# A change to a kernel

A Trainium2 kernel in raw Bass. Each change is traced through the code before it is run; then its result is given, and at the end why.

## The inputs

The reference program's inputs, by name, type and shape:

~~~text
L0_attn_x: float32 [8, 512, 128]
L0_attn_w_qkv: float32 [128, 384]
L0_attn_w_out: float32 [128, 128]
L0_attn_b_out: float32 [128]
L0_ffn_w_gate: float32 [352, 128]
L0_ffn_w_up: float32 [352, 128]
L0_ffn_w_down: float32 [128, 352]
L1_attn_Wq: float32 [128, 128]
L1_attn_bq: float32 [128]
L1_attn_Wk: float32 [128, 128]
L1_attn_bk: float32 [128]
L1_attn_Wv: float32 [128, 128]
L1_attn_bv: float32 [128]
L1_attn_Wo: float32 [128, 128]
L1_attn_bo: float32 [128]
L1_ffn_Wr1: float32 [128, 32]
L1_ffn_br1: float32 [32]
L1_ffn_Wr2: float32 [32, 8]
L1_ffn_br2: float32 [8]
L1_ffn_Ws1: float32 [128, 512]
L1_ffn_bs1: float32 [512]
L1_ffn_Ws2: float32 [512, 128]
L1_ffn_bs2: float32 [128]
L1_ffn_We1: float32 [8, 128, 512]
L1_ffn_be1: float32 [8, 512]
L1_ffn_We2: float32 [8, 512, 128]
L1_ffn_be2: float32 [8, 128]
~~~

## The kernel

This version passes the check below. Parts that the changes do not touch are left out, as marked.

~~~python
import concourse.bass as bass
from concourse import mybir
from concourse.alu_op_type import AluOpType as ALU
from contextlib import ExitStack
FP32 = mybir.dt.float32
BF16 = mybir.dt.bfloat16
I32 = mybir.dt.int32
U32 = mybir.dt.uint32
ACT = mybir.ActivationFunctionType
AX = mybir.AxisListType
P = 128
B, T = 8, 512
NT = T // P
# ... lines 14 to 22 left out
E, FE = 8, 512
EC = FE // P
EPS = 1e-5
SCALE = 1.0 / float(HD) ** 0.5
SLOTS = 16
NEX = 2
NMX = 3
# ... lines 30 to 36 stand in the diff
NW = 4
LAST = B - 1
# ... lines 39 to 48 left out
def phase(l, b):
    if l == 0:
        return max(0, 2 * b - 1)
    return 2 * b + 2 if b < LAST else 2 * B - 1
class Banks:
# ... lines 54 to 58 left out
        return self.at(name)
    def at(self, name):
# ... lines 61 to 67 stand in the diff
            return ctx.enter_context(nc.sbuf_tensor(name, shape, dt))
        def sem(name):
            return ctx.enter_context(nc.semaphore(name))
        ident = sb("ident", [P, P])
# ... lines 72 to 81 left out
        w2_sb = sb("w2_sb", [P, EC, P])
        b2_sb = sb("b2_sb", [E + 1, P])
# ... lines 84 to 95 stand in the diff
        veps = [sb("veps0", [P, NT]), sb("veps1", [P, NT])]
        rstd = [sb("rstd0", [P, NT]), sb("rstd1", [P, NT])]
        qk_f = sb("qk_f", [P, 2, T])
        parts = sb("parts", [P, NP, 2, T], BF16)
        vs = [sb("vs0", [P, NT, NH, 2 * VW]), sb("vs1", [P, NT, NH, 2 * VW])]
        qs = [sb("qs0", [P, NH, T], BF16), sb("qs1", [P, NH, T], BF16)]
        ks = [sb("ks0", [P, NH, T], BF16), sb("ks1", [P, NH, T], BF16)]
        qm = [sb("qm0", [P, NH // 4, T], BF16), sb("qm1", [P, NH // 4, T], BF16)]
        km = [sb("km0", [P, NH // 4, T], BF16), sb("km1", [P, NH // 4, T], BF16)]
        nm = [sb("nm0", [P, NT, NH]), sb("nm1", [P, NT, NH])]
        nm_hl = sb("nm_hl", [NH // 2, 2, 2, T], BF16)
        ex = sb("ex", [P, NEX, HG, T])
# ... lines 108 to 121 left out
        hs = sb("hs", [P, EC, T])
        r1_sb = sb("r1_sb", [32, T])
        lg, lsort, le = sb("lg", [P, NT, E]), sb("lsort", [P, NT, E]), sb("le", [P, NT, E])
        lidx, lidxf = sb("lidx", [P, NT, E], U32), sb("lidxf", [P, NT, E])
        gsum, gpair, e2 = sb("gsum", [P, NT]), sb("gpair", [P, NT, 2]), sb("e2", [P, NT])
        tg = sb("tg", [P, B, 2, NT])
        oh = sb("oh", [P, B, 2, NT, E])
# ... lines 129 to 131 left out
        w9T = sb("w9T", [E + 1, T])
        count = sb("count", [P, E])
        place, picked = sb("place", [P, NT, E]), sb("picked", [P, 2, NT, E])
        pos = sb("pos", [P, B, 2, NT])
        pos_i = sb("pos_i", [P, B, 2, NT], I32)
# ... lines 137 to 154 stand in the diff
        acc = ctx.enter_context(nc.psum_tensor("sums", [P, 512], FP32))
        mx = [ctx.enter_context(nc.psum_tensor(f"mx{i}", [P, 2, 512], FP32)) for i in range(NMX)]
        ring, pairs, row_sets = Banks(1), Banks(NMX), Banks(1)
        ring_full, ring_free = sem("ring_full"), sem("ring_free")
        acc_free = sem("acc_free")
        mx_full = [sem(f"mx_full{i}") for i in range(NMX)]
        mx_free = [sem(f"mx_free{i}") for i in range(NMX)]
        weights_in, fp4_in, qkv0_in = sem("weights_in"), sem("fp4_in"), sem("qkv0_in")
        consts_set, vec_set = sem("consts_set"), sem("vec_set")
        fp4_done, ones_set = sem("fp4_done"), sem("ones_set")
        x_in = sem("x_in")
        var_ready = [sem("var_ready0"), sem("var_ready1")]
        rstd_ready = [sem("rstd_ready0"), sem("rstd_ready1")]
        xn_ready = [sem("xn_ready0"), sem("xn_ready1")]
        acc0_ready, macc_ready = sem("acc0_ready"), sem("macc_ready")
        qk_split, p3_ready = sem("qk_split"), sem("p3_ready")
        early_out, late_out = sem("early_out"), sem("late_out")
        max_in = [[sem(f"max_in{l}_{g}") for g in range(4)] for l in range(2)]
        stack_in = [[sem(f"stack_in{l}_{h}") for h in range(2)] for l in range(2)]
        rows_in = [[sem(f"rows_in{l}_{h}") for h in range(2)] for l in range(2)]
        pv_done = sem("pv_done")
        xq_ready, h_ready = sem("xq_ready"), sem("h_ready")
        rounded = sem("rounded")
        xq_scaled, h_scaled, high_ready = sem("xq_scaled"), sem("h_scaled"), sem("high_ready")
# ... lines 179 to 185 stand in the diff
        yb_in, fb_in, result_out = [sem("yb_in0"), sem("yb_in1")], [sem("fb_in0"), sem("fb_in1")], sem("result_out")
        summed = sem("summed")
# ... lines 188 to 190 left out
        def wait(eng, s, value):
            if value > 0:
                eng.wait_ge(s, value)
        def ring_read(eng, name):
            eng.wait_ge(ring_free, ring.at(name)[1] + 1)
# ... lines 196 to 206 left out
        def _(pe):
            def to_ring(name):
                _, before = ring.take(name)
                wait(pe, ring_free, before)
                return ring_bank
            def transpose_tiles(name, src, cols=P):
                bank = to_ring(name)
                for t in range(NT):
                    done = pe.transpose(bank[0:cols, t * P:(t + 1) * P], src(t), ident[:, :])
                done.then_inc(ring_full, 1)
            def product(name, lhsT, rhs, rows=P, width=T):
                bank = to_ring(name)
                pe.matmul(bank[0:rows, 0:width], lhsT, rhs, start=True, stop=True).then_inc(ring_full, 1)
            def token_product(name, src, w, width=P):
# ... lines 221 to 223 left out
                done.then_inc(ring_full, 1)
            def to_pair(name):
                p, before = pairs.take(name)
                wait(pe, mx_free[p], before)
# ... lines 228 to 260 left out
            def ffn_down(b):
# ... lines 262 to 267 left out
                done.then_inc(ring_full, 1)
# ... lines 269 to 310 left out
            def sums_transposed(l, b, t):
# ... lines 312 to 314 left out
                for i in range(4):
                    done = pe.transpose(bank[:, i * P:(i + 1) * P], pv_sb[:, i % 2, (t + i // 2) * P:(t + i // 2 + 1) * P], ident[:, :])
                done.then_inc(ring_full, 1)
            def attention_transposed(l, b):
                ring_read(pe, ("oT", l, b, 2))
                transpose_tiles(("aT", l, b), lambda t: att[:, t, :])
            def attention_out(l, b):
                ring_read(pe, ("aT", l, b))
# ... lines 323 to 329 stand in the diff
            def k1(b):
                product(("k1", b), wk1_sb[:, :], xnT[1][:, :])
# ... lines 332 to 335 left out
            def router_logits(b):
                ring_read(pe, ("r1", b))
# ... lines 338 to 344 left out
            def ranks(b):
# ... lines 346 to 352 left out
                done.then_inc(ring_full, 1)
# ... lines 354 to 356 left out
            def shared_out(b):
                ring_read(pe, ("wT", b))
                pair_read(pe, ("H", b, 1))
                bank = to_ring(("o", b))
                for t in range(NT):
                    for c in range(EC):
                        pe.matmul(bank[:, t * P:(t + 1) * P], hs[:, c, t * P:(t + 1) * P], w2_sb[:, c, :], start=c == 0, stop=False)
# ... lines 364 to 373 stand in the diff
                ring_read(pe, ("T", i))
                bank, full = to_pair(("TH", i))
                for c in range(EC):
                    done = pe.matmul(bank[:, c // 2, c % 2 * TS:(c % 2 + 1) * TS], wbuf[i % NW][:, c * P:(c + 1) * P], xgT[i % 2],
                                     start=True, stop=True)
                done.then_inc(full, 1)
            def tile_out(i):
                pair_read(pe, ("TH", i))
                bank = to_ring(("TO", i))
# ... lines 383 to 386 left out
                done.then_inc(ring_full, 1)
# ... lines 388 to 478 left out
            def turn_a(b):
                for k in range(SLOTS):
# ... lines 481 to 488 left out
                    if b >= 1:
                        maxima(1, b - 1, k)
# ... lines 491 to 498 stand in the diff
                        score_pair(1, b - 1, k, 0)
                    else:
# ... lines 501 to 510 left out
            def tile_step(i):
                if i == 0:
                    tile_in(0)
                if i + 1 < NTILE:
                    tile_in(i + 1)
                if i < NTILE:
                    tile_hidden(i)
                if i >= 1:
                    tile_out(i - 1)
# ... lines 520 to 525 left out
            pe.wait_ge(vec_set, 1)
            for n, (name, a) in enumerate((("wg", 0), ("wu", 3))):
# ... lines 528 to 531 left out
                done.then_inc(ring_full, 1)
# ... lines 533 to 536 left out
            done.then_inc(ring_full, 1)
            quantized_x(0)
            for u in range(SLOTS):
                if u == 2:
                    ring_read(pe, "wd")
# ... lines 542 to 550 left out
            pe.wait_ge(weights_in, 16 * N_WEIGHT_DMAS)
            for b in range(B):
# ... lines 553 to 560 stand in the diff
                score_pair(1, LAST, k, 0)
# ... lines 562 to 570 left out
        def _(act):
            def from_ring(name):
                act.wait_ge(ring_full, ring.at(name)[1] + 1)
# ... lines 574 to 581 left out
            def values0(b):
                bank = from_ring(("v0", b))
                wait(act, pv_done, slot_of(0, b - 1, SLOTS) if b else 0)
                act.copy(vs[0][:, :, :, VW:VW + HD].rearrange("p t h d -> p (t h) d"),
                         bank[:, :].rearrange("p (n d) -> p n d", d=HD)).then_inc(ring_free, 1)
            def qk_out(l, b, m):
                wait(act, p3_ready, phase(l, b))
# ... lines 589 to 596 left out
            def shared_hidden(b, i):
                bank, free = from_pair(("H", b, i))
                if b == 0:
                    act.wait_ge(zero_out, 16 * NZERO)
                c = 2 * i
                act.activation(hs[:, c, :], bank[:, 0, :], ACT.Silu, bias=b1_sb[:, c:c + 1])
                act.activation(hs[:, c + 1, :], bank[:, 1, :], ACT.Silu, bias=b1_sb[:, c + 1:c + 2]).then_inc(free, 1)
            def exponentials(l, b, k, i):
                s = slot_of(l, b, k)
                if i == 0:
                    wait(act, pv_done, s - NEX + 1)
# ... lines 608 to 612 left out
            def max_rows(l, b, half):
                layer, batches = rows_before(l, b)
                wait(act, rows_in[layer][half], batches * N_ROWS)
# ... lines 616 to 622 left out
                act.activation(le[:, :, :], le[:, :, :], ACT.Exp).then_inc(le_ready, 1)
# ... lines 624 to 629 stand in the diff
                    done = act.activation(hm[i % 2][:, c, :], bank[:, c // 2, c % 2 * TS:(c % 2 + 1) * TS], ACT.Silu,
                                          bias=wbuf[i % NW][:, FE + EC * P + c:FE + EC * P + c + 1])
                done.then_inc(free, 1)
# ... lines 633 to 709 left out
            def turn_a(b):
                for k in range(SLOTS):
                    if b <= LAST:
                        exponentials(0, b, k, 0)
                    work_a(b, k, "a")
# ... lines 715 to 722 stand in the diff
                        exponentials(1, b - 1, k, 0)
                    work_b(b, k, "a")
# ... lines 725 to 730 stand in the diff
                    act.dma_start(work[0:n, (a + c) * P:(a + c + 1) * P], w[f:f + n, :]).then_inc(fp4_in, 16)
# ... lines 732 to 735 left out
            act.wait_ge(vec_set, 1)
# ... lines 737 to 747 left out
            for b in range(B):
# ... lines 749 to 756 stand in the diff
                if k == 9:
# ... lines 758 to 763 left out
        def _(dve):
            def from_ring(name):
                dve.wait_ge(ring_full, ring.at(name)[1] + 1)
# ... lines 767 to 771 left out
            def norm_stats(l, b):
                src = x_sb if l == 0 else x1
                if l == 0:
                    dve.wait_ge(x_in, b * 16 + 16)
                wait(dve, xn_ready[l], b)
# ... lines 777 to 783 left out
                dve.tensor_scalar(veps[l][:, :], mv[l][:, :, 1], EPS, None, ALU.add).then_inc(var_ready[l], 1)
            def split_first(l, b):
                s = phase(l, b)
                wait(dve, early_out, s * N_EARLY)
                wait(dve, late_out, s * N_LATE)
# ... lines 789 to 795 left out
            def values1(b):
                bank = from_ring(("v1", b))
                wait(dve, pv_done, slot_of(1, b - 1, SLOTS) if b else 0)
                dve.tensor_tensor(vs[1][:, :, :, VW:VW + HD], bank[:, :].rearrange("p (t h d) -> p t h d", t=NT, d=HD),
                                  bv_sb[:, :].rearrange("p (h d) -> p h d", d=HD).unsqueeze(1).broadcast_to([P, NT, NH, HD]),
                                  ALU.add).then_inc(ring_free, 1)
# ... lines 802 to 830 left out
            def quantize_x(b, step):
                src = xn[0][:, :, :].rearrange("p t c -> p (t c)")
                dst = xq[:, :, :].rearrange("p t c -> p (t c)")
                if step == 0:
                    dve.wait_ge(xn_ready[0], b + 1)
                    wait(dve, ring_full, ring.at(("xqT", b - 1))[1] + 1 if b else 0)
                    wait(dve, xq_ready, b)
                    wait(dve, h_ready, 2 * b)
                    dve.drain()
                    quantize_scales(src, T, qsc[0])
                if step == 1:
                    wait(dve, h_ready, 2 * b)
                    quantize_binades(dst, src, T).then_inc(xq_scaled, 1)
            def quantize_h(b, i, step):
                h = h_sb[:, 2 * i:2 * i + 2, :].rearrange("p t f -> p (t f)")
                if step == 0:
                    wait(dve, xq_ready, b + 1)
                    wait(dve, h_ready, 2 * b + i - 1)
                    dve.drain()
                    quantize_scales(h, 2 * F0, qsc[i])
                if step == 1:
                    wait(dve, h_ready, 2 * b + i)
                    quantize_binades(h, h, 2 * F0).then_inc(h_scaled, 1)
            def ffn_up(b, i):
# ... lines 855 to 857 left out
                dve.tensor_tensor(h, h, bank[:, :, 0:F0], ALU.mult).then_inc(free, 1)
            def ffn_down(b):
# ... lines 860 to 862 left out
                dve.tensor_tensor(a, a, bank[:, :], ALU.add).then_inc(ring_free, 1)
            def maxima(l, b, u):
                g, t = u // NT, u % NT
                for i in range(2):
                    bank, free = from_pair(("M", l, b, u, i))
                    h = 4 * g + 2 * i
                    dve.tensor_reduce(nm[l][:, t, h:h + 2], bank[:, :, :], AX.X, ALU.max, negate=True).then_inc(free, 1)
            def max_rows(l, b, half):
                bank = from_ring(("m", l, b, half))
                dve.wait_ge(high_ready, row_sets.at((l, b, half))[1] + 1)
                dve.tensor_tensor(nm_hl[:, half, 1, :], bank[0:NH // 2, :], nm_hl[:, half, 0, :], ALU.subtract).then_inc(ring_free, 1)
            def sums_divided(l, b, t):
# ... lines 875 to 879 left out
                dve.tensor_tensor(att[:, t:t + 2, :].rearrange("p t (i q d) -> p (t i) q d", q=2, d=HD), heads[:, :, :, 0:HD],
                                  r.unsqueeze(3).broadcast_to([P, NH, 2, HD]), ALU.mult).then_inc(ring_free, 1)
            def add_projection(l, b):
                bank = from_ring(("out", l, b))
                if l == 0:
                    wait(dve, macc_ready, b)
                    wait(dve, xn_ready[1], b)
# ... lines 887 to 890 left out
                dve.tensor_tensor(dst.rearrange("p t c -> p (t c)"), res.rearrange("p t c -> p (t c)"),
                                  bank[:, :], ALU.add).then_inc(ring_free, 1)
            def router_sort(b):
                bank = from_ring(("lg", b))
                dve.tensor_tensor(lg[:, :, :], bank[:, 0:NT * E].rearrange("p (t e) -> p t e", e=E),
                                  br2_sb[:, :].unsqueeze(1).broadcast_to([P, NT, E]), ALU.add).then_inc(ring_free, 1)
# ... lines 897 to 900 left out
                dve.tensor_tensor(le[:, :, :], lsort[:, :, :], lsort[:, :, 0:1].broadcast_to([P, NT, E]), ALU.subtract).then_inc(lgd_ready, 1)
            def router_choice(b):
                for t in range(NT):
                    dve.max_index(lidx[:, t, :], lsort[:, t, :], lg[:, t, :])
# ... lines 905 to 910 stand in the diff
                dve.drain()
                wait(dve, ring_full, ring.at(("rank", b - 1))[1] + 1 if b else 0)
                dve.tensor_tensor(mask[:, 0:NT, :], oh[:, b, 0, :, :], oh[:, b, 1, :, :], ALU.add).then_inc(mask_ready, 1)
            def gate_difference(b):
                dve.wait_ge(le_ready, b + 1)
                dve.tensor_reduce(gsum[:, :], le[:, :, :], AX.X, ALU.add)
# ... lines 917 to 919 left out
                dve.tensor_tensor(gpair[:, :, :], le[:, :, 0:2], gsum[:, :].unsqueeze(2).broadcast_to([P, NT, 2]), ALU.mult)
                dve.drain()
                dve.tensor_tensor(e2[:, :], gpair[:, :, 0], gpair[:, :, 1], ALU.subtract).then_inc(gd_ready, 1)
            def router_weights(b):
# ... lines 924 to 930 left out
                wait(dve, ring_full, ring.at(("wT", b - 1))[1] + 1 if b else 0)
                dve.tensor_tensor(w9[:, :, 1:E + 1], wa[:, :, :], wb[:, :, :], ALU.add).then_inc(w9_ready, 1)
            def places(b):
# ... lines 934 to 937 left out
                dve.tensor_tensor(count[:, :], count[:, :], bank[:, NT * E:NT * E + E], ALU.add).then_inc(ring_free, 1)
                for c in range(2):
                    dve.tensor_tensor(picked[:, c, :, :], oh[:, b, c, :, :], place[:, :, :], ALU.mult)
                dve.drain()
                dve.tensor_reduce(pos[:, b, :, :], picked[:, :, :, :], AX.X, ALU.add)
                dve.drain()
                dve.tensor_copy(pos_i[:, b, :, :], pos[:, b, :, :]).then_inc(pos_ready, 1)
            def shared_out(b):
# ... lines 946 to 948 left out
                dve.tensor_tensor(m, m, bank[:, :], ALU.add).then_inc(ring_free, 1)
            def tile_table():
                def over(a):
# ... lines 952 to 960 stand in the diff
                dve.tensor_scalar(tiles_i[:, :], n_exp[:, :], float(TS - 1), None, ALU.add)
# ... lines 962 to 964 left out
                dve.tensor_copy(tiles[:, :], tiles_i[:, :])
# ... lines 966 to 1007 stand in the diff
                    tile_in(0)
                if i + 1 < NTILE:
                    tile_in(i + 1)
                if i >= 1:
                    tile_out(i - 1)
            def combine(b):
                if b < LAST:
                    dve.wait_ge(fb_in[b % 2], 16 * (b // 2 + 1))
                    dst = fb[b % 2]
# ... lines 1017 to 1023 stand in the diff
                                                        ALU.mult, ALU.add)
                    if c == 0:
                        dve.drain()
                done.then_inc(summed, 1)
# ... lines 1028 to 1072 left out
            def work_b(b, k, place):
# ... lines 1074 to 1100 left out
                else:
# ... lines 1102 to 1106 left out
                    if at == (14, "b"):
                        places(b)
# ... lines 1109 to 1115 stand in the diff
                    work_a(b, k, "b")
# ... lines 1117 to 1124 stand in the diff
                    work_b(b, k, "b")
                    if b + 1 <= LAST:
# ... lines 1127 to 1145 left out
            dve.memset(w9[:, :, 0:1], 1.0).then_inc(vec_set, 1)
# ... lines 1147 to 1175 left out
            dve.wait_ge(weights_in, 16 * N_WEIGHT_DMAS)
            for b in range(B):
# ... lines 1178 to 1185 stand in the diff
                combine(b)
            sums_divided(1, LAST, 0)
# ... lines 1188 to 1191 left out
        def _(pool):
            def normalize(l, b):
                src = x_sb if l == 0 else x1
                pool.wait_ge(var_ready[l], b + 1)
                pool.tensor_tensor(rstd[l][:, :], veps[l][:, :], minus_half[:, :], ALU.pow).then_inc(rstd_ready[l], 1)
                pool.wait_ge(rstd_ready[l], b + 1)
                if b >= 1:
                    if l == 0:
                        pool.wait_ge(xq_ready, b)
# ... lines 1201 to 1208 stand in the diff
                    ring_read(pool, ("out", 0, b - 2))
                pool.tensor_tensor(acc0[:, b % 2, :, :], x_sb[:, :, :], bo_sb[0][:, :].unsqueeze(1).broadcast_to([P, NT, P]),
                                   ALU.add).then_inc(acc0_ready, 1)
            def residual1(b):
                if b >= 2:
                    pool.wait_ge(base_out, 16 * (b - 1))
                pool.tensor_tensor(macc[:, b % 2, :, :], x1[:, :, :], bo_sb[1][:, :].unsqueeze(1).broadcast_to([P, NT, P]),
                                   ALU.add).then_inc(macc_ready, 1)
# ... lines 1217 to 1223 left out
            def round_and_scale(d, n, qsc, done, count):
                for op in (ALU.add, ALU.subtract):
                    pool.tensor_tensor(d, d, binade[:, 0:n], op).then_inc(rounded, 1)
                    pool.wait_ge(rounded, 2 * count + (1 if op == ALU.add else 2))
                d3 = d.rearrange("p (k q) -> p k q", q=QB)
                pool.tensor_tensor(d3, d3, per_block(qsc, n), ALU.mult).then_inc(done, 1)
            def round_x(b):
                pool.wait_ge(xq_scaled, b + 1)
                round_and_scale(xq[:, :, :].rearrange("p t c -> p (t c)"), T, qsc[0], xq_ready, 3 * b)
# ... lines 1233 to 1235 left out
            def scatter(b):
                pool.wait_ge(pos_ready, b + 1)
                if b == 0:
                    pool.wait_ge(zero_out, 16 * NZERO)
                for c in range(2):
# ... lines 1241 to 1264 stand in the diff
                    pool.memset(rows[:, first:NH:2, :].bitcast(FP32), value).then_inc(ones_set, 1)
                    pool.wait_ge(ones_set, l * 4 + n + 1)
            pool.memset(work[:, :], 0.0).then_inc(consts_set, 1)
            pool.memset(ident[:, :], 0.0).then_inc(consts_set, 1)
            pool.memset(upper_f[:, :], 1.0).then_inc(consts_set, 1)
            pool.wait_ge(consts_set, 3)
            pool.affine_select(out=ident[:, :], in_=ident[:, :], compare_op=ALU.not_equal, fill=1.0,
                               base=0, pattern=[[-1, P]], channel_multiplier=1).then_inc(consts_set, 1)
            pool.affine_select(out=upper_f[:, :], in_=upper_f[:, :], compare_op=ALU.is_gt, fill=0.0,
                               base=0, pattern=[[1, P]], channel_multiplier=-1)
# ... lines 1275 to 1281 stand in the diff
            normalize(0, 0)
            set_ones(0)
# ... lines 1284 to 1290 left out
            for b in range(B):
# ... lines 1292 to 1305 left out
                    round_h(b + 1, 0)
                if b + 2 <= LAST:
# ... lines 1308 to 1323 stand in the diff
            def load_x(b):
                if b >= 1:
                    sp.wait_ge(acc0_ready, b)
                    sp.wait_ge(xn_ready[0], b)
                sp.dma_start(x_sb[:, :, :], x[b].rearrange("(t p) c -> p t c", p=P)).then_inc(x_in, 16)
            def by_row(l, b, m):
                return scratch[b % 2, l, m].rearrange("h (d n) t -> (h d) n t", n=8)
            def store_early(l, b):
                sp.wait_ge(qk_split, phase(l, b) + 1)
                q, k = by_row(l, b, 0), by_row(l, b, 1)
                for i in range(2):
                    sp.dma_start(q[:, 2 * i:2 * i + 2, :], parts[:, i:i + 1, 0, :].broadcast_to([P, 2, T])).then_inc(early_out, 16)
                    sp.dma_start(k[:, 2 * i:2 * i + 2, :], parts[:, 0:2, 1, :]).then_inc(early_out, 16)
            def store_late(l, b):
                sp.wait_ge(p3_ready, phase(l, b) + 1)
                q, k = by_row(l, b, 0), by_row(l, b, 1)
                sp.dma_start(q[:, 4:6, :], parts[:, 0:2, 0, :]).then_inc(late_out, 16)
                sp.dma_start(q[:, 6:8, :], parts[:, 2:3, 0, :].broadcast_to([P, 2, T])).then_inc(late_out, 16)
                sp.dma_start(k[:, 4:6, :], parts[:, 2:3, 1, :].broadcast_to([P, 2, T])).then_inc(late_out, 16)
                sp.dma_start(k[:, 6:8, :], parts[:, 0:2, 1, :]).then_inc(late_out, 16)
                for m in range(2):
                    sp.dma_start(rest[b % 2, l, m].rearrange("h d t -> (h d) t"), parts[:, NP - 1, m, :]).then_inc(late_out, 16)
            def load_max(l, b):
                sp.wait_ge(early_out, (phase(l, b) + 1) * N_EARLY)
                if b >= 1:
                    p, before = pairs.at(("M", l, b - 1, SLOTS - 1, 1))
                    sp.wait_ge(mx_full[p], before + 1)
                for g in range(4):
                    for m, dst in ((0, qm[l]), (1, km[l])):
                        src = scratch[b % 2, l, m, 4 * g:4 * g + 4].rearrange("h (d n) t -> (h d) n t", n=8)
                        sp.dma_start(dst[:, g, :], src[:, 0:EARLY, :]).then_inc(max_in[l][g], 16)
            def load_stacks(l, b, half):
                if half == 0:
                    sp.wait_ge(late_out, (phase(l, b) + 1) * N_LATE)
                if b >= 1:
                    sp.wait_ge(pv_done, slot_of(l, b - 1, 8 * half + 8))
                for m, dst in ((1, ks[l]), (0, qs[l])):
                    for u in range(2):
                        heads = slice(half * 8 + u, half * 8 + 8, 2)
                        sp.dma_start(dst[main_rows(u), heads, :], scratch[b % 2, l, m, heads].rearrange("h r t -> r h t")).then_inc(stack_in[l][half], 16)
                        sp.dma_start(dst[rest_rows(u), heads, :], rest[b % 2, l, m, heads].rearrange("h d t -> d h t")).then_inc(stack_in[l][half], 16)
            def load_rows(l, b, half):
                ring_read(sp, ("m", l, b, half))
                for a in range(2):
# ... lines 1368 to 1373 stand in the diff
            def store_result(b):
                sp.wait_ge(summed, b + 1)
                src = fb[b % 2] if b < LAST else macc[:, LAST % 2, :, :]
                sp.dma_start(out[b].rearrange("(t p) c -> p t c", p=P), src).then_inc(result_out, 16)
            load_x(0)
            sp.dma_start(wqkv_sb[:, :], w_qkv).then_inc(qkv0_in, 16)
            for dst, src in [(wo_sb[0][:, :], w_out0), (wo_sb[1][:, :], woT),
# ... lines 1381 to 1385 left out
                             (wr1_sb[:, :], wr1), (br1_sb[:, :], br1.rearrange("(p a) -> p a", a=1)),
                             (wr2_sb[:, :], wr2), (br2_sb[:, :], br2.partition_broadcast(P)),
                             (w1_sb[:, :], w1s), (b1_sb[:, :], b1s), (w2_sb[:, :, :], w2s), (b2_sb[:, :], b2)]:
                sp.dma_start(dst, src).then_inc(weights_in, 16)
# ... lines 1390 to 1392 left out
            sp.wait_ge(ones_set, 4)
            load_stacks(0, 0, 0)
# ... lines 1395 to 1404 stand in the diff
                    load_rows(0, b, 1)
                if b >= 2:
# ... lines 1407 to 1428 left out
                    load_rows(0, b + 1, 0)
                store_early(1, b)
# ... lines 1431 to 1447 stand in the diff
                    sp.wait_ge(base_out, 16 * (b + 1))
                    sp.dma_start(fb[b % 2], base[b].rearrange("(t p) c -> p t c", p=P)).then_inc(fb_in[b % 2], 16)
# ... lines 1450 to 1452 left out
def kernel(**inputs):
# ... lines 1454 to 1461 left out
    arrays = {
# ... lines 1463 to 1465 left out
        "wqT": a("L1_attn_Wq").T, "wkT": a("L1_attn_Wk").T, "wvT": a("L1_attn_Wv").T, "woT": a("L1_attn_Wo").T,
        "bq": a("L1_attn_bq"), "bk": a("L1_attn_bk"), "bv": a("L1_attn_bv"), "bo": a("L1_attn_bo"),
        "wr1": a("L1_ffn_Wr1"), "br1": a("L1_ffn_br1"), "wr2": a("L1_ffn_Wr2"), "br2": a("L1_ffn_br2"),
        "w1s": a("L1_ffn_Ws1"), "b1s": a("L1_ffn_bs1").reshape(EC, P).T,
        "w2s": a("L1_ffn_Ws2").reshape(EC, P, P).transpose(1, 0, 2),
        "wmoe": np.concatenate([w1, w2, b1], axis=2).reshape(E * P, WROW),
        "b2": np.concatenate([a("L1_ffn_bs2")[None], a("L1_ffn_be2")]),
    }
    arrays = {name: np.ascontiguousarray(v) for name, v in arrays.items()}
    nc = bacc.Bacc("TRN2", target_bir_lowering=False, num_devices=1)
# ... lines 1476 to 1485 stand in the diff
~~~

## The check

Each version is built for the chip and then run in the instruction-level simulator with its race detector on. The run must end, and the outputs must be finite and agree with the reference within bounds. A version can fail by a data race, a semaphore race, a deadlock, NaN or inf, wrong values, a read of memory that it has not written, or a refusal by the build. The simulator fills memory that was never written with NaN and refuses most reads of bytes that still belong to an earlier tile.

## Change 1, to the kernel above

~~~diff
--- before.py
+++ after.py
@@ -30,7 +30,11 @@
 TWO_ONES = 1.0 + 127 * 2.0 ** -16
 CAP = B * T
 ROWS = E * CAP
-NZERO = ROWS // (16 * P)
+XW = P + 2
+ZR = 8
+NZERO = ROWS // (ZR * P)
+PLANE = B * T + 1
+FIRST_TILE = 6
 TS = 256
 NTILE = 2 * CAP // TS + E - 1
 WROW = FE + EC * P + EC
@@ -61,7 +65,7 @@
         i = self.place[name]
         return i % self.n, i // self.n
 def two_layers(nc, x, w_qkv, w_out0, b_out0, w_gate, w_up, w_down, wqT, wkT, wvT, woT, bq, bk, bv, bo,
-               wr1, br1, wr2, br2, w1s, b1s, w2s, wmoe, b2, scratch, rest, xsort, ysort, base, out):
+               wr1, br1, wr2, br2, w1s, b1s, w2s, wmoe, b2, scratch, rest, xsort, y2, base, out):
     ctx = ExitStack()
     with ctx:
         def sb(name, shape, dt=FP32):
@@ -84,12 +88,12 @@
         wgT, wuT = sb("wgT", [P, F0]), sb("wuT", [P, F0])
         wdT = sb("wdT", [P, 3, P])
         iota8, ebase = sb("iota8", [P, E]), sb("ebase", [P, E])
-        iota_t, prow = sb("iota_t", [P, NTILE]), sb("prow", [P, 2])
+        iota_t, token = sb("iota_t", [P, NTILE]), sb("token", [P, NT])
         minus_half = sb("minus_half", [P, NT])
         upper_f = sb("upper_f", [P, P])
         upper, ones = sb("upper", [P, P], BF16), sb("ones", [P, P], BF16)
         x_sb = sb("x_sb", [P, NT, P])
-        xn = [sb("xn0", [P, NT, P]), sb("xn1", [P, NT, P])]
+        xn = [sb("xn0", [P, NT, P]), sb("xn1", [P, NT, XW])]
         xnT = [sb("xnT0", [P, T]), sb("xnT1", [P, T])]
         stats = [sb("stats0", [P, NT, 6]), sb("stats1", [P, NT, 6])]
         mv = [sb("mv0", [P, NT, 2]), sb("mv1", [P, NT, 2])]
@@ -137,18 +141,22 @@
         tiles_i, tiles = sb("tiles_i", [P, E], I32), sb("tiles", [P, E])
         n_exp, ends, shift = sb("n_exp", [P, E]), sb("ends", [P, E]), sb("shift", [P, E])
         one8 = sb("one8", [P, E])
-        t_exp, t_row, row = sb("t_exp", [P, NTILE]), sb("t_row", [P, NTILE]), sb("row", [P, NTILE, 2])
-        w_idx, x_idx = sb("w_idx", [P, NTILE], I32), sb("x_idx", [P, NTILE, 2], I32)
-        y_idx = sb("y_idx", [P, B, 2, NT], I32)
+        t_exp, t_row = sb("t_exp", [P, NTILE]), sb("t_row", [P, NTILE])
+        w_row, x_row = sb("w_row", [P, NTILE], I32), sb("x_row", [P, NTILE], I32)
+        plane = [sb("plane0", [P, 2]), sb("plane1", [P, 2])]
+        no_token = [sb("no_token0", [P, 2]), sb("no_token1", [P, 2])]
+        aside = sb("aside", [P, NTILE, 2])
+        y_row = sb("y_row", [P, NTILE, 2], I32)
         spare = [qs[0][:, :, :].rearrange("p h t -> p (h t)").bitcast(FP32), ks[0][:, :, :].rearrange("p h t -> p (h t)").bitcast(FP32)]
         wbuf = [spare[i // 2][:, i % 2 * WROW:(i % 2 + 1) * WROW] for i in range(NW)]
-        xg = [spare[i][:, 2 * WROW:2 * WROW + 2 * P] for i in range(2)]
-        xgT = [spare[i][:, 2 * WROW + 2 * P:2 * WROW + 4 * P] for i in range(2)]
-        yo = [spare[i][:, 2 * WROW + 4 * P:2 * WROW + 6 * P] for i in range(2)]
+        xg = [spare[i][:, 2 * WROW:2 * WROW + 2 * XW].rearrange("p (h c) -> p h c", c=XW) for i in range(2)]
+        xgT = [spare[i][:, 2 * WROW + 2 * XW:2 * WROW + 2 * XW + 2 * P] for i in range(2)]
+        yo = [spare[i][:, 2 * WROW + 2 * XW + 2 * P:2 * WROW + 2 * XW + 4 * P] for i in range(2)]
         hm = [work[:, 0:EC * TS].rearrange("p (c t) -> p c t", c=EC),
               h_sb[:, :, :].rearrange("p t f -> p (t f)")[:, 0:EC * TS].rearrange("p (c t) -> p c t", c=EC)]
-        prod = spare[0][:, 2 * WROW + 6 * P:2 * WROW + 6 * P + B * 2 * NT * E]
-        after = spare[1][:, 2 * WROW + 6 * P:2 * WROW + 6 * P + NTILE * E].rearrange("p (i e) -> p i e", e=E)
+        over_tiles = [spare[i][:, 2 * WROW + 2 * XW + 4 * P:2 * WROW + 2 * XW + 4 * P + NTILE * E].rearrange("p (i e) -> p i e", e=E)
+                      for i in range(2)]
+        after, used = over_tiles
         yb = [spare[i][:, 0:2 * T].rearrange("p (c t d) -> p c t d", c=2, t=NT) for i in range(2)]
         fb = [spare[i][:, 2 * T:3 * T].rearrange("p (t d) -> p t d", t=NT) for i in range(2)]
         ring_bank = ctx.enter_context(nc.psum_tensor("ring", [P, 512], FP32))
@@ -179,7 +187,7 @@
         lgd_ready, le_ready, gd_ready, e2_ready = sem("lgd_ready"), sem("le_ready"), sem("gd_ready"), sem("e2_ready")
         mask_ready, w9_ready, pos_ready = sem("mask_ready"), sem("w9_ready"), sem("pos_ready")
         scattered, zero_out, base_out = sem("scattered"), sem("zero_out"), sem("base_out")
-        tiles_ready = sem("tiles_ready")
+        tiles_ready, y_row_ready = sem("tiles_ready"), sem("y_row_ready")
         w_in = [sem(f"w_in{i}") for i in range(NW)]
         xg_in = [sem(f"xg_in{i}") for i in range(2)]
         y_out = [sem("y_out0"), sem("y_out1")]
@@ -323,7 +331,7 @@
                 token_product(("out", l, b), attT, wo_sb[l][:, :])
             def norm1(b):
                 pe.wait_ge(xn_ready[1], b + 1)
-                transpose_tiles(("xT1", b), lambda t: xn[1][:, t, :])
+                transpose_tiles(("xT1", b), lambda t: xn[1][:, t, 0:P])
             def q1(b):
                 ring_read(pe, ("xT1", b))
                 product(("q1", b), wq1_sb[:, :], xnT[1][:, :])
@@ -364,10 +372,10 @@
                     done = pe.matmul(bank[:, t * P:(t + 1) * P], w9T[:, t * P:(t + 1) * P], b2_sb[:, :], start=False, stop=True)
                 done.then_inc(ring_full, 1)
             def tile_in(i):
-                pe.wait_ge(xg_in[i % 2], (i // 2 + 1) * 32)
+                pe.wait_ge(xg_in[i % 2], (i // 2 + 1) * 16)
                 bank = to_ring(("T", i))
                 for h in range(2):
-                    done = pe.transpose(bank[:, h * P:(h + 1) * P], xg[i % 2][:, h * P:(h + 1) * P], ident[:, :])
+                    done = pe.transpose(bank[:, h * P:(h + 1) * P], xg[i % 2][:, h, 0:P], ident[:, :])
                 done.then_inc(ring_full, 1)
             def tile_hidden(i):
                 pe.wait_ge(w_in[i % NW], (i // NW + 1) * 16)
@@ -491,8 +499,8 @@
                     flush_sums()
                     if b <= LAST:
                         pending.append((slot_of(0, b, k), 0, b, k))
-                    else:
-                        tile_step(k)
+                    elif k >= FIRST_TILE:
+                        tile_step(k - FIRST_TILE)
             def turn_b(b):
                 for k in range(SLOTS):
                     if b >= 1:
@@ -553,8 +561,8 @@
                 turn_a(b)
                 turn_b(b)
             turn_a(B)
-            for i in range(SLOTS, NTILE + 1):
-                if i == SLOTS:
+            for i in range(SLOTS - FIRST_TILE, NTILE + 1):
+                if i == SLOTS - FIRST_TILE:
                     max_rows(1, LAST, 1)
                 tile_step(i)
             for k in range(SLOTS):
@@ -624,6 +632,10 @@
             def router_tanh(b):
                 act.wait_ge(gd_ready, b + 1)
                 act.activation(e2[:, :], e2[:, :], ACT.Tanh, scale=0.25).then_inc(e2_ready, 1)
+            def clear_rows(i):
+                if i < NZERO:
+                    act.dma_start(xsort[i * ZR * P:(i + 1) * ZR * P, :].rearrange("(p r) c -> p (r c)", p=P),
+                                  hs[:, 0:3, :].rearrange("p c t -> p (c t)")[:, 0:ZR * XW]).then_inc(zero_out, 16)
             def tile_hidden(i):
                 bank, free = from_pair(("TH", i))
                 for c in range(EC):
@@ -715,8 +727,10 @@
                     if b <= LAST:
                         exponentials(0, b, k, 1)
                     work_a(b, k, "b")
-                    if b > LAST:
-                        tile_hidden(k)
+                    if b == 0:
+                        clear_rows(k)
+                    if b > LAST and k >= FIRST_TILE:
+                        tile_hidden(k - FIRST_TILE)
             def turn_b(b):
                 for k in range(SLOTS):
                     if b >= 1:
@@ -725,6 +739,8 @@
                     if b >= 1:
                         exponentials(1, b - 1, k, 1)
                     work_b(b, k, "b")
+                    if b == 0:
+                        clear_rows(SLOTS + k)
             act.wait_ge(consts_set, 1)
             for a, w in ((0, w_gate), (3, w_up)):
                 for c, (f, n) in enumerate(FC):
@@ -749,8 +765,8 @@
                 turn_a(b)
                 turn_b(b)
             turn_a(B)
-            for i in range(SLOTS, NTILE):
-                if i == SLOTS:
+            for i in range(SLOTS - FIRST_TILE, NTILE):
+                if i == SLOTS - FIRST_TILE:
                     max_rows(1, LAST, 1)
                 tile_hidden(i)
             for k in range(SLOTS):
@@ -905,6 +921,7 @@
                 dve.drain()
                 dve.tensor_copy(lidxf[:, :, :], lidx[:, :, :])
                 dve.drain()
+                dve.tensor_copy(xn[1][:, :, P + 1], lidxf[:, :, 0])
                 for c in range(2):
                     dve.tensor_tensor(oh[:, b, c, :, :], iota8[:, :].unsqueeze(1).broadcast_to([P, NT, E]),
                                       lidxf[:, :, c:c + 1].broadcast_to([P, NT, E]), ALU.is_equal)
@@ -952,9 +969,6 @@
                     return a[:, :].unsqueeze(1).broadcast_to([P, NTILE, E])
                 def each(a):
                     return a[:, :].unsqueeze(2).broadcast_to([P, NTILE, E])
-                def both(a):
-                    return a[:, :].unsqueeze(2).broadcast_to([P, NTILE, 2])
-                p3 = prod[:, 0:NTILE * E].rearrange("p (i e) -> p i e", e=E)
                 dve.drain()
                 dve.tensor_tensor(n_exp[:, :], count[:, :], ebase[:, :], ALU.subtract)
                 dve.drain()
@@ -966,42 +980,34 @@
                 dve.drain()
                 dve.tensor_tensor_scan(ends[:, :], one8[:, :], tiles[:, :], 0.0, ALU.mult, ALU.add)
                 dve.drain()
-                dve.tensor_tensor(shift[:, :], ends[:, :], tiles[:, :], ALU.subtract)
                 dve.tensor_tensor(after[:, :, :], each(iota_t), over(ends), ALU.is_ge)
                 dve.drain()
-                dve.scalar_tensor_tensor(shift[:, :], shift[:, :], float(TS), ebase[:, :], ALU.mult, ALU.subtract)
                 dve.tensor_reduce(t_exp[:, :], after[:, :, :], AX.X, ALU.add)
-                dve.tensor_tensor(p3, after[:, :, :], over(tiles), ALU.mult)
+                dve.tensor_tensor(used[:, :, :], after[:, :, :], over(tiles), ALU.mult)
                 dve.drain()
                 dve.tensor_scalar(t_exp[:, :], t_exp[:, :], float(E - 1), None, ALU.min)
-                dve.tensor_reduce(t_row[:, :], p3, AX.X, ALU.add)
+                dve.tensor_reduce(t_row[:, :], used[:, :, :], AX.X, ALU.add)
                 dve.drain()
                 dve.tensor_tensor(t_row[:, :], iota_t[:, :], t_row[:, :], ALU.subtract)
-                dve.drain()
-                dve.scalar_tensor_tensor(row[:, :, :], both(t_row), float(TS), prow[:, :].unsqueeze(1).broadcast_to([P, NTILE, 2]),
-                                         ALU.mult, ALU.add)
-                dve.tensor_scalar(w_idx[:, :], t_exp[:, :], float(P), prow[:, 0:1], ALU.mult, ALU.add)
-                dve.drain()
-                dve.scalar_tensor_tensor(row[:, :, :], both(t_exp), float(CAP), row[:, :, :], ALU.mult, ALU.add)
-                dve.drain()
-                dve.tensor_scalar(x_idx[:, :, :], row[:, :, :], float(ROWS - 1), None, ALU.min).then_inc(tiles_ready, 1)
-            def result_rows():
-                o3 = oh[:, :, :, :, :].rearrange("p b c t e -> p (b c t) e")
-                p3 = prod[:, :].rearrange("p (n e) -> p n e", e=E)
-                n = B * 2 * NT
-                dve.tensor_tensor(p3, o3, shift[:, :].unsqueeze(1).broadcast_to([P, n, E]), ALU.mult)
-                dve.drain()
-                dve.tensor_reduce(own_shift, p3, AX.X, ALU.add)
-                dve.drain()
-                dve.tensor_tensor(y_idx[:, :, :, :].rearrange("p b c t -> p (b c t)"), pos[:, :, :, :].rearrange("p b c t -> p (b c t)"),
-                                  own_shift, ALU.add).then_inc(tiles_ready, 1)
-            own_shift = after[:, 0:8, :].rearrange("p i e -> p (i e)")
+                dve.tensor_scalar(w_row[:, :], t_exp[:, :], float(P), None, ALU.mult)
+                dve.drain()
+                dve.tensor_scalar(t_row[:, :], t_row[:, :], float(TS), None, ALU.mult)
+                dve.drain()
+                dve.scalar_tensor_tensor(t_row[:, :], t_exp[:, :], float(CAP), t_row[:, :], ALU.mult, ALU.add)
+                dve.drain()
+                dve.tensor_scalar(x_row[:, :], t_row[:, :], float(ROWS - TS), None, ALU.min).then_inc(tiles_ready, 1)
             def tile_in(i):
                 bank = from_ring(("T", i))
                 dve.tensor_copy(xgT[i % 2], bank[:, 0:TS]).then_inc(ring_free, 1)
+                dve.tensor_scalar(plane[i % 2][:, :], xg[i % 2][:, :, P + 1], t_exp[:, i:i + 1], float(PLANE), ALU.not_equal, ALU.mult)
+                dve.scalar_tensor_tensor(no_token[i % 2][:, :], xg[i % 2][:, :, P], 0.0, aside[:, i, :], ALU.is_equal, ALU.mult)
+                dve.drain()
+                dve.tensor_tensor(plane[i % 2][:, :], plane[i % 2][:, :], xg[i % 2][:, :, P], ALU.add)
+                dve.drain()
+                dve.tensor_tensor(y_row[:, i, :], plane[i % 2][:, :], no_token[i % 2][:, :], ALU.add).then_inc(y_row_ready, 1)
             def tile_out(i):
                 bank = from_ring(("TO", i))
-                wait(dve, y_out[i % 2], i // 2 * 16)
+                wait(dve, y_out[i % 2], i // 2 * 32)
                 dve.tensor_copy(yo[i % 2], bank[:, 0:TS]).then_inc(ring_free, 1)
             def tile_step(i):
                 if i == 0:
@@ -1017,7 +1023,7 @@
                 else:
                     dve.drain()
                     dst = macc[:, LAST % 2, :, :]
-                dve.wait_ge(yb_in[b % 2], 16 * 8 * (b // 2 + 1))
+                dve.wait_ge(yb_in[b % 2], 32 * (b // 2 + 1))
                 for c in range(2):
                     for t in range(NT):
                         done = dve.scalar_tensor_tensor(dst[:, t, :], yb[b % 2][:, c, t, :], tg[:, b, c, t:t + 1], dst[:, t, :],
@@ -1109,7 +1115,6 @@
                     if at == (14, "c"):
                         router_weights(b)
                         tile_table()
-                        result_rows()
             def turn_a(b):
                 for k in range(SLOTS):
                     work_a(b, k, "a")
@@ -1117,8 +1122,8 @@
                     if b >= 1:
                         maxima(1, b - 1, k)
                     work_a(b, k, "c")
-                    if b > LAST:
-                        tile_step(k)
+                    if b > LAST and k >= FIRST_TILE:
+                        tile_step(k - FIRST_TILE)
             def turn_b(b):
                 for k in range(SLOTS):
                     work_b(b, k, "a")
@@ -1178,8 +1183,8 @@
                 turn_a(b)
                 turn_b(b)
             turn_a(B)
-            for i in range(SLOTS, NTILE + 1):
-                if i == SLOTS:
+            for i in range(SLOTS - FIRST_TILE, NTILE + 1):
+                if i == SLOTS - FIRST_TILE:
                     max_rows(1, LAST, 1)
                 tile_step(i)
             for b in range(LAST):
@@ -1201,8 +1206,10 @@
                     else:
                         pool.wait_ge(scattered, 16 * 8 * b)
                     ring_read(pool, (f"xT{l}", b - 1))
+                if l == 1:
+                    pool.tensor_scalar(xn[1][:, :, P], token[:, :], float(b * T + 1), None, ALU.add)
                 for t in range(NT):
-                    done = pool.tensor_scalar(xn[l][:, t, :], src[:, t, :], mv[l][:, t, 0:1], rstd[l][:, t:t + 1], ALU.subtract, ALU.mult)
+                    done = pool.tensor_scalar(xn[l][:, t, 0:P], src[:, t, :], mv[l][:, t, 0:1], rstd[l][:, t:t + 1], ALU.subtract, ALU.mult)
                 done.then_inc(xn_ready[l], 1)
             def residual0(b):
                 if b >= 2:
@@ -1241,24 +1248,12 @@
                     for t in range(NT):
                         pool.indirect_dma_start(out=xsort[:, :], out_offset=bass.IndirectOffsetOnAxis(ap=pos_i[:, b, c, t:t + 1], axis=0),
                                                 in_=xn[1][:, t, :], in_offset=None).then_inc(scattered, 16)
-            def fetch_weights(i):
-                if i >= NW:
-                    pool.wait_ge(ring_full, ring.at(("TO", i - NW))[1] + 1)
-                pool.indirect_dma_start(out=wbuf[i % NW], out_offset=None, in_=wmoe[:, :],
-                                        in_offset=bass.IndirectOffsetOnAxis(ap=w_idx[:, i:i + 1], axis=0)).then_inc(w_in[i % NW], 16)
-            def fetch_tokens(i):
-                if i >= 2:
-                    pool.wait_ge(ring_full, ring.at(("T", i - 2))[1] + 1)
+            def scatter_results(i):
+                pool.wait_ge(y_row_ready, i + 1)
+                ring_read(pool, ("TO", i))
                 for h in range(2):
-                    pool.indirect_dma_start(out=xg[i % 2][:, h * P:(h + 1) * P], out_offset=None, in_=xsort[:, :],
-                                            in_offset=bass.IndirectOffsetOnAxis(ap=x_idx[:, i, h:h + 1], axis=0)).then_inc(xg_in[i % 2], 16)
-            def fetch_results(b):
-                if b >= 2:
-                    pool.wait_ge(summed, b - 1)
-                for c in range(2):
-                    for t in range(NT):
-                        pool.indirect_dma_start(out=yb[b % 2][:, c, t, :], out_offset=None, in_=ysort[:, :],
-                                                in_offset=bass.IndirectOffsetOnAxis(ap=y_idx[:, b, c, t:t + 1], axis=0)).then_inc(yb_in[b % 2], 16)
+                    pool.indirect_dma_start(out=y2[:, :], out_offset=bass.IndirectOffsetOnAxis(ap=y_row[:, i, h:h + 1], axis=0),
+                                            in_=yo[i % 2][:, h * P:(h + 1) * P], in_offset=None).then_inc(y_out[i % 2], 16)
             def set_ones(l):
                 for n, (rows, first, value) in enumerate([(qs[l][0:HALF], 1, 0.0), (ks[l][0:32], 1, 0.0),
                                                           (ks[l][32:HALF], 1, TWO_ONES), (ks[l][HALF:HALF + 32], 0, TWO_ONES)]):
@@ -1275,7 +1270,9 @@
             pool.iota(iota8[:, :], pattern=[[1, E]], base=0, channel_multiplier=0, allow_small_or_imprecise_dtypes=True)
             pool.iota(ebase[:, :], pattern=[[CAP, E]], base=0, channel_multiplier=0, allow_small_or_imprecise_dtypes=True)
             pool.iota(iota_t[:, :], pattern=[[1, NTILE]], base=0, channel_multiplier=0, allow_small_or_imprecise_dtypes=True)
-            pool.iota(prow[:, :], pattern=[[P, 2]], base=0, channel_multiplier=1,
+            pool.iota(aside[:, :, :], pattern=[[2 * TS, NTILE], [2 * P, 2]], base=2 * PLANE, channel_multiplier=2,
+                      allow_small_or_imprecise_dtypes=True)
+            pool.iota(token[:, :], pattern=[[P, NT]], base=0, channel_multiplier=1,
                       allow_small_or_imprecise_dtypes=True).then_inc(consts_set, 1)
             pool.memset(minus_half[:, :], -0.5).then_inc(consts_set, 1)
             pool.wait_ge(consts_set, 6)
@@ -1308,16 +1305,8 @@
                     normalize(0, b + 2)
                     residual0(b + 2)
             scatter(LAST)
-            pool.wait_ge(scattered, 16 * 8 * B)
-            pool.wait_ge(tiles_ready, 1)
             for i in range(NTILE):
-                fetch_weights(i)
-                fetch_tokens(i)
-            pool.wait_ge(tiles_ready, 2)
-            pool.wait_ge(y_out[0], 16 * ((NTILE + 1) // 2))
-            pool.wait_ge(y_out[1], 16 * (NTILE // 2))
-            for b in range(B):
-                fetch_results(b)
+                scatter_results(i)
             pool.wait_ge(result_out, 16 * B)
         @block.sync
         def _(sp):
@@ -1368,6 +1357,17 @@
                     for u in range(2):
                         r = max_row(u, a)
                         sp.dma_start(qs[l][r:r + 1, half * 8 + u:half * 8 + 8:2, :], nm_hl[u:NH // 2:2, half, a, :]).then_inc(rows_in[l][half], 16)
+            def fetch_weights(i):
+                first = sp.value_load(w_row[0:1, i:i + 1], min_val=0, max_val=(E - 1) * P)
+                if i >= NW:
+                    sp.wait_ge(ring_full, ring.at(("TO", i - NW))[1] + 1)
+                sp.dma_start(wbuf[i % NW], wmoe[bass.ds(first, P), :]).then_inc(w_in[i % NW], 16)
+            def fetch_tokens(i):
+                first = sp.value_load(x_row[0:1, i:i + 1], min_val=0, max_val=ROWS - TS)
+                if i >= 2:
+                    sp.wait_ge(ring_full, ring.at(("T", i - 2))[1] + 1)
+                    sp.wait_ge(y_row_ready, i - 1)
+                sp.dma_start(xg[i % 2], xsort[bass.ds(first, TS), :].rearrange("(h p) c -> p h c", p=P)).then_inc(xg_in[i % 2], 16)
             def store_base(b):
                 ring_read(sp, ("out", 1, b))
                 sp.dma_start(base[b].rearrange("(t p) c -> p t c", p=P), macc[:, b % 2, :, :]).then_inc(base_out, 16)
@@ -1395,10 +1395,6 @@
             load_stacks(0, 0, 1)
             load_x(1)
             sp.wait_ge(ones_set, 8)
-            sp.wait_ge(vec_set, 1)
-            for i in range(NZERO):
-                sp.dma_start(xsort[i * 16 * P:(i + 1) * 16 * P, :].rearrange("(p r) c -> p (r c)", p=P),
-                             hs[:, :, :].rearrange("p c t -> p (c t)")).then_inc(zero_out, 16)
             load_rows(0, 0, 0)
             for b in range(B + 1):
                 if b <= LAST:
@@ -1431,17 +1427,27 @@
                 load_max(1, b)
                 store_late(1, b)
                 load_stacks(1, b, 0)
+            store_base(LAST - 1)
+            sp.wait_ge(tiles_ready, 1)
+            sp.wait_ge(scattered, 16 * 8 * B)
+            for i in range(NW - 2):
+                fetch_weights(i)
             for i in range(NTILE):
                 if i == 4:
-                    store_base(LAST - 1)
-                if i == 8:
                     load_rows(1, LAST, 0)
-                if i == SLOTS - 1:
+                if i == 12:
                     load_rows(1, LAST, 1)
-                ring_read(sp, ("TO", i))
-                sp.dma_start(ysort[i * TS:(i + 1) * TS, :].rearrange("(h p) c -> p h c", p=P),
-                             yo[i % 2].rearrange("p (h c) -> p h c", c=P)).then_inc(y_out[i % 2], 16)
+                fetch_tokens(i)
+                if i + NW - 2 < NTILE:
+                    fetch_weights(i + NW - 2)
+            sp.wait_ge(y_out[0], 32 * ((NTILE + 1) // 2))
+            sp.wait_ge(y_out[1], 32 * (NTILE // 2))
             for b in range(B):
+                if b >= 2:
+                    sp.wait_ge(summed, b - 1)
+                for c in range(2):
+                    first = c * PLANE + 1 + b * T
+                    sp.dma_start(yb[b % 2][:, c, :, :], y2[first:first + T, :].rearrange("(t p) c -> p t c", p=P)).then_inc(yb_in[b % 2], 16)
                 if b < LAST:
                     if b >= 2:
                         sp.wait_ge(result_out, 16 * (b - 1))
@@ -1476,10 +1482,10 @@
     args = {name: nc.dram_tensor(name, v.shape, FP32, kind="ExternalInput").ap() for name, v in arrays.items()}
     scratch = nc.dram_tensor("scratch", (2, 2, 2, NH, HALF, T), BF16, kind="Internal").ap()
     rest = nc.dram_tensor("rest", (2, 2, 2, NH, HD, T), BF16, kind="Internal").ap()
-    xsort = nc.dram_tensor("xsort", (ROWS, P), FP32, kind="Internal").ap()
-    ysort = nc.dram_tensor("ysort", (NTILE * TS, P), FP32, kind="Internal").ap()
+    xsort = nc.dram_tensor("xsort", (ROWS, XW), FP32, kind="Internal").ap()
+    y2 = nc.dram_tensor("y2", (3 * PLANE + 2 * NTILE * TS, P), FP32, kind="Internal").ap()
     base = nc.dram_tensor("base", (B, T, P), FP32, kind="Internal").ap()
     out = nc.dram_tensor("out", (B, T, P), FP32, kind="ExternalOutput").ap()
-    two_layers(nc, **args, scratch=scratch, rest=rest, xsort=xsort, ysort=ysort, base=base, out=out)
+    two_layers(nc, **args, scratch=scratch, rest=rest, xsort=xsort, y2=y2, base=base, out=out)
     r = run_bass_kernel_spmd(nc, [arrays], core_ids=[0])
     return r.results[0]["out"]
~~~

### Trace

**Step 1. The hunks, in order.**
- Constants: XW=130, ZR=8, NZERO=32768/1024=32, PLANE=4097, FIRST_TILE=6.
- Signature: `ysort` gives way to `y2`.
- SBUF: `prow` becomes `token`; `xn[1]` is 130 wide; `w_row`, `x_row`, `plane`, `no_token`, `aside`, `y_row` appear; the `spare` slices move.
- Semaphore `y_row_ready` is new.
- PE: `xn[1][:, t, 0:P]`; `xg_in` counts by 16; tiles start at k=6.
- ACT: `clear_rows`, tiles start at k=6.
- DVE: column P+1 write, shorter table, `y_row` arithmetic, `y_out` by 32, `yb_in` by 32.
- Pool: column P write, `scatter_results`, new iotas; the fetches leave.
- SP: dynamic fetches, zeroing removed, `store_base(LAST - 1)` moved, plain result loads.
- DRAM: `xsort` 130 wide, `y2` of 3*4097+2*39*256 = 32259 rows.

**Step 2. Space inside `spare`.** Each holds 16*512 bf16 = 4096 fp32. WROW=512+512+4=1028, so the weights end at 2056, `xg` at 2316, `xgT` at 2572, `yo` at 2828, and `over_tiles` at 2828+39*8=3140. No overlap. `yb` (0:1024) and `fb` (1024:1536) lie over `wbuf`; `yb` loads follow the full `y_out` waits, which follow every TO.

**Step 3. Zeroing.** Source `hs[:, 0:3, :]` has 1536 columns and 1040 are taken; the destination is 1024 rows as [128, 8*130]. Calls k and 16+k over batch 0 give exactly 32. Are the zeros in `hs` visible to ACT? The removed SP block waited `vec_set` 1, and `act.wait_ge(vec_set, 1)` stands before the loop. Pool's scatter(0) waits for `16 * NZERO`=512, so zeroes land before rows.

Can ACT block on itself? `shared_hidden(0, i)` waits for 512, and clears 16..31 are issued only in turn_b(0). If shared_hidden(0) sat inside turn_b(0), ACT would never issue the rest. Its call site is left out. DVE's `work_b` has a separate `else` holding `places(b)` and `tile_table()`, which looks like the last batch being treated differently, with earlier batches' routed work in the next turn_a. This is not proved; it remains a risk. The same holds for Pool's place of scatter(0).

**Step 4. Extra columns of `xn[1]`.** Pool writes column P as t*128+p+b*512+1, after waiting `scattered` 128*b, so scatter(b-1) has finished reading. It is in front of the instructions whose last one raises `xn_ready[1]`. DVE writes P+1 in router_choice(b), after the logits, which come after PE's xn_ready wait; that chain also covers scatter(b-1). The source `lidxf` stands behind a drain. Later drains precede `pos_ready`, which scatter(b) waits for. Row width 130 matches `xsort`.

**Step 5. The table.** `used` and `after` are written behind drains. `t_exp` is clamped, drained, then read by `w_row`; `t_row` is subtracted, drained, scaled, drained, combined, drained, and `x_row` carries `tiles_ready`. The drains cover `w_row` too. The last fetch start is at most 32768-256. SP waits for `tiles_ready` before its first `value_load`.

**Step 6. Row numbers of results.** A real row gives token+1+b*512, plus 4097 if its first expert differs from `t_exp`. The reader takes `c * PLANE + 1 + b * T`, matching c=0 and c=1. Every token has two distinct experts, so both planes are fully written before being read. An empty row has zero in column P and gets aside = 8194+512i+256h+2p, plus 0 or 4097. Even values belong to expert 0 tiles, odd to the others, so they do not collide. The maximum is 8194+19456+256+254+4097 = 32257, below 32259.

**Step 7. Surplus tiles.** With all eight `after` true, `t_exp`=7 and t_row=i-total, so tiles past the total reread expert 7's rows from its start. For a total of 36, tile 36 repeats expert 7's first tile, with real tokens. Does it write other values? The weights and rows are the same, so the values are identical. Is the second write ordered after the first? The distance is expert 7's tile count. DVE's tile_out(i) waits `y_out[i % 2]` at i//2*32, all same-parity tiles up to i-2, and tile_out(i-1) waited for i-3 and lower. Pool waits `ring_read(pool, ("TO", i))`. A distance of 2 or more is ordered; only an expert with at most 256 assignments of 8192 would break this. Surplus beyond expert 7's rows reads zeros and uses its own `aside`.

**Step 8. Tile buffers.** fetch_tokens(2) waits T(0) and y_row_ready 1, so both PE and DVE are done with xg[0]; for i=38 it waits T(36) and 37. DVE reads `xg` after T(i), which follows PE's xg_in wait. `plane` has a drain between dependent instructions. `y_row_ready` sits on the last. fetch_weights(i) waits TO(i-4), which closes the buffer reuse. `y_out` totals are 20*32=640 and 19*32=608, both matched. No later DMA of the same parity can fill a count early.

Operand forms: the scalar pointer `t_exp[:, i:i+1]` with an immediate, and an int32 SBUF output, are ordinary for DVE. Pool's compute instructions touch only SBUF. Plain SP copies neither cast nor transpose.

**Step 9. Progress on SP.** At iteration i SP issues tokens(i), then weights(i+2), which waits TO(i-2). That comes in PE step i-1, needing tokens(i) and weights(i-1): both issued. At i=12 `load_rows(1, LAST, 1)` waits for a product made before step 10, which needs only tokens to 10. At i=4 the half 0 product is needed; PE can reach k=9 with tokens 0..3, and the maxima for half 0 end at k=7. Its exact place is left out; k=8 or 9 works.

`store_base(LAST - 1)` now precedes every fetch. PE must issue ("out",1,6) before tile_in(0) at k=6. Its place is left out; the start at 6 leaves room for it, without proof.

**Step 10. Results.** yb(b) waits `summed` b-1 for b≥2; each gets two DMAs, 32, and combine waits 32*(b//2+1). Matched. Pool's final result wait remains valid.

**Step 11. Weighing.** No printed line yields a wrong row, a missing wait or an unwritten read. The riskiest new access is the repeated write to `y2` by surplus tiles, closed by `wait(dve, y_out[i % 2], i // 2 * 32)` together with the TO wait on Pool. The remaining danger is a deadlock at unprinted call sites: ACT's clears against shared_hidden(0), and `store_base` ahead of the fetches. The forecast is a pass.

Verdict before the run: it passes the check (chance of passing: 76 in 100).

### Result

The version passed the check. It also gave the right result on a Trainium2 chip.

## Why change 1 passed

A near version failed with a data race:

~~~text
RaceCondition: Single-core race (core 0)
WRITE(y2) without proper synchronization with prior op WRITE(y2) that updates y_out0 to 16, but this WRITE only waited on y_out0 >= 0. Both are SDMA packets (numbered per (queue, engine) ring, over the whole run, in the order their producers registered them): prior is packets on SWDGE queue 0 (qPoolDynamic) engines 0,1,2,3,4,5,6,7,8,9,10,11,12,13,14,15 (#64 on engine 0); current is packets on SWDGE queue 0 (qPoolDynamic) engines 0,1,2,3,4,5,6,7,8,9,10,11,12,13,14,15 (#65 on engine 0): the two DMAs spray these bytes over their engines differently (or the simulator does not know which engine mov [cut]
[cut]
~~~

From that version to this one:

~~~diff
--- before.py
+++ after.py
@@ -145,4 +145,6 @@
         w_row, x_row = sb("w_row", [P, NTILE], I32), sb("x_row", [P, NTILE], I32)
         plane = [sb("plane0", [P, 2]), sb("plane1", [P, 2])]
+        no_token = [sb("no_token0", [P, 2]), sb("no_token1", [P, 2])]
+        aside = sb("aside", [P, NTILE, 2])
         y_row = sb("y_row", [P, NTILE, 2], I32)
         spare = [qs[0][:, :, :].rearrange("p h t -> p (h t)").bitcast(FP32), ks[0][:, :, :].rearrange("p h t -> p (h t)").bitcast(FP32)]
@@ -999,6 +1001,9 @@
                 dve.tensor_copy(xgT[i % 2], bank[:, 0:TS]).then_inc(ring_free, 1)
                 dve.tensor_scalar(plane[i % 2][:, :], xg[i % 2][:, :, P + 1], t_exp[:, i:i + 1], float(PLANE), ALU.not_equal, ALU.mult)
-                dve.drain()
-                dve.tensor_tensor(y_row[:, i, :], plane[i % 2][:, :], xg[i % 2][:, :, P], ALU.add).then_inc(y_row_ready, 1)
+                dve.scalar_tensor_tensor(no_token[i % 2][:, :], xg[i % 2][:, :, P], 0.0, aside[:, i, :], ALU.is_equal, ALU.mult)
+                dve.drain()
+                dve.tensor_tensor(plane[i % 2][:, :], plane[i % 2][:, :], xg[i % 2][:, :, P], ALU.add)
+                dve.drain()
+                dve.tensor_tensor(y_row[:, i, :], plane[i % 2][:, :], no_token[i % 2][:, :], ALU.add).then_inc(y_row_ready, 1)
             def tile_out(i):
                 bank = from_ring(("TO", i))
@@ -1266,4 +1271,6 @@
             pool.iota(ebase[:, :], pattern=[[CAP, E]], base=0, channel_multiplier=0, allow_small_or_imprecise_dtypes=True)
             pool.iota(iota_t[:, :], pattern=[[1, NTILE]], base=0, channel_multiplier=0, allow_small_or_imprecise_dtypes=True)
+            pool.iota(aside[:, :, :], pattern=[[2 * TS, NTILE], [2 * P, 2]], base=2 * PLANE, channel_multiplier=2,
+                      allow_small_or_imprecise_dtypes=True)
             pool.iota(token[:, :], pattern=[[P, NT]], base=0, channel_multiplier=1,
                       allow_small_or_imprecise_dtypes=True).then_inc(consts_set, 1)
@@ -1477,5 +1484,5 @@
     rest = nc.dram_tensor("rest", (2, 2, 2, NH, HD, T), BF16, kind="Internal").ap()
     xsort = nc.dram_tensor("xsort", (ROWS, XW), FP32, kind="Internal").ap()
-    y2 = nc.dram_tensor("y2", (2 * PLANE, P), FP32, kind="Internal").ap()
+    y2 = nc.dram_tensor("y2", (3 * PLANE + 2 * NTILE * TS, P), FP32, kind="Internal").ap()
     base = nc.dram_tensor("base", (B, T, P), FP32, kind="Internal").ap()
     out = nc.dram_tensor("out", (B, T, P), FP32, kind="ExternalOutput").ap()
~~~

Where it could most easily have broken is the result row of an empty slot in a partly filled tile. Such a row is zero in column P of `xsort`. In the near version `y_row` was then only `plane` plus 0, so every empty slot went to row 0 or row 4097. `scatter_results` issues two indirect DMAs per tile with no wait between them, so both can write the same row.

The message shows this. The prior write raises `y_out0` to 16, and the current one waited only for 0. Packets #64 and #65 follow the 64 token scatters (8 batches, 2 choices, 4 tiles), so the pair is likely tile 0's h=0 and h=1.

The line that prevents it is `no_token[i % 2][:, :], xg[i % 2][:, :, P], 0.0, aside[:, i, :], ALU.is_equal, ALU.mult`. For an empty slot it yields 8194+512i+256h+2p, to which `plane` adds 0 or 4097. These rows are all distinct, start above the last real row 8193 and end at 32257, inside the 32259 rows of `y2`.

The deciding rule comes from the message: overlapping writes of two Pool DMAs need a semaphore wait or an explicit drain between them. The DMA page agrees that one queue does not order two DMAs. Rows 0 and 4097 are never loaded into `yb`, so wrong values on a chip from the near version are unlikely; not run there.

The trace in hindsight. The forecast was right. Step 6 decided it: it showed that empty rows get separate even or odd places beyond both planes, which is what the near version lacked. Step 11 nevertheless ranked the surplus tiles as riskiest, while the near run broke on empty rows. Step 7 left open an expert 7 with a single tile. The rewrite then lies one tile away, with no `y_out` wait between; this version still has that case. Steps 3 and 9 rested on left-out call sites (ACT's clears against `shared_hidden(0)`, and `store_base(LAST - 1)` ahead of the fetches). The pass settles both doubts, since no deadlock occurred.

To carry over. When computed indices replace a contiguous store by an indirect scatter, work out where padding rows land: two Pool DMAs in flight that share even an unread dump row are unordered writes unless each row is distinct or a semaphore wait or an explicit Pool drain separates them.
